# A change to a kernel

A Trainium2 kernel in raw Bass. Each change is traced through the code before it is run; then its result is given, and at the end why.

## The inputs

From the reference program:

~~~python
kernel_name = 'mk_lm_tower_d2_tok_ids256_r4_2a8898'
~~~

The reference program's inputs, by name, type and shape:

~~~text
x: int32 [128, 128]
L0_tok_emb_2: float32 [125000, 64]
L0_tok_emb_3: float32 [125000, 64]
L0_tok_emb_4: float32 [125000, 64]
L0_attn_Wq: float32 [64, 64]
L0_attn_bq: float32 [64]
L0_attn_Wk: float32 [64, 64]
L0_attn_bk: float32 [64]
L0_attn_Wv: float32 [64, 64]
L0_attn_bv: float32 [64]
L0_ffn_route_id: int32 [64]
L0_ffn_Wi: float32 [128, 64]
L0_ffn_bi: float32 [128]
L0_ffn_Wr: float32 [2, 16, 128, 128]
L0_ffn_br: float32 [2, 16, 128]
L0_ffn_Ws: float32 [2, 1, 128, 128]
L0_ffn_bs: float32 [2, 1, 128]
L0_ffn_Wo: float32 [64, 128]
L0_ffn_bo: float32 [64]
L1_attn_w_qkv: float32 [64, 192]
L1_attn_b_qkv: float32 [192]
L1_attn_norm_g: float32 [64]
L1_attn_norm_b: float32 [64]
L1_attn_w_fc1: float32 [64, 192]
L1_attn_b_fc1: float32 [192]
L1_attn_w_fc2: float32 [192, 64]
L1_attn_b_fc2: float32 [64]
L1_ffn_Wq_pk: float32 [64, 512]
L1_ffn_pk_keys: float32 [2, 64, 8, 32]
L1_ffn_Wq: float32 [64, 512]
L1_ffn_keys_table: float32 [32768, 64]
L1_ffn_values_table: float32 [32768, 64]
L1_ffn_Wo: float32 [512, 64]
~~~

## The kernel

This version passes the check below. Parts that the changes do not touch are left out, as marked.

~~~python
import numpy as np
import concourse.bass as bass
from concourse import mybir
from contextlib import ExitStack
ACT = mybir.ActivationFunctionType
ALU = mybir.AluOpType
# ... lines 7 to 12 stand in the diff
PRIME, VOCAB = 31, 125000
HID, EXPERTS, GROUP = 128, 16, 2
ROUTES = SEQS // GROUP
EXPERT_ROW = 2 * HID + 2
HEAD_DIM = 16
MLP, MLP_HALF = 192, 96
HEADS, KEYS, KEY_DIM, TOP = 8, 64, 32, 16
EPS = 1e-5
MASKED = -1e30
REPLACED = -3.0e38
STAIRS = [(0, 1, 16), (1, 1, 8), (2, 1, 5), (3, 1, 4), (4, 1, 3), (5, 3, 2), (8, 8, 1)]
PAIRS = sum(n * m for _, n, m in STAIRS)
# ... lines 25 to 30 stand in the diff
    c = np.zeros((128, C_COLS), np.float32)
    c[:, C_ID:C_ID + 128] = np.eye(128)
    c[:, C_CAUSAL:C_CAUSAL + 128] = np.triu(np.full((128, 128), MASKED), 1)
    head = np.arange(DIM) // HEAD_DIM
    c[:DIM, C_BLOCK:C_BLOCK + DIM] = np.where(head[:, None] == head[None, :], 0.0, MASKED)
    c[:, C_IOTA:C_IOTA + PAIRS] = np.arange(PAIRS)
    for n, g in enumerate(GRAMS):
        c[g - 1:, C_GRAM + n] = 1.0 / (len(GRAMS) + 1)
# ... lines 39 to 46 stand in the diff
            return ctx.enter_context(nc.sbuf_tensor(name, shape, dt))
        def pb(name):
            return ctx.enter_context(nc.psum_tensor(name, [128, 512], F32))
        def sem(name):
            return ctx.enter_context(nc.semaphore(name))
        expert_table = nc.dram_tensor("expert_table", ((EXPERTS + 1) * 128, EXPERT_ROW), F32).ap()
        C = sb("C", [128, C_COLS])
        ident = C[:, C_ID:C_ID + 128]
        causal = C[:, C_CAUSAL:C_CAUSAL + 128]
# ... lines 56 to 68 left out
        keys_sb = sb("keys_sb", [128, 4, 4, KEYS])
        wq_sb = sb("wq_sb", [DIM, HEADS * DIM])
        wo_sb = sb("wo_sb", [DIM, HEADS, DIM])
# ... lines 72 to 76 left out
        quot = sb("quot", [SEQS, 3, TOK])
        index_all = sb("index_all", [TOK, SEQS + 3, INDEX_COLS], I32)
# ... lines 79 to 89 stand in the diff
        stats = sb("stats", [TOK, 6])
# ... lines 91 to 106 left out
        probs = sb("probs", [TOK, TOK])
        rowsum = sb("rowsum", [TOK, 1])
        rsum = sb("rsum", [TOK, 1])
        probsT = sb("probsT", [TOK, TOK])
# ... lines 111 to 114 left out
        mixn = sb("mixn", [DIM, DIM])
        mixT = sb("mixT", [DIM, DIM])
        geluT = sb("geluT", [MLP_HALF, 2, TOK])
        qpkT = sb("qpkT", [128, 4, TOK])
        sims = sb("sims", [TOK, 2 * HEADS, KEYS])
        top = sb("top", [TOK, 2, 2, TOP])
        pos = sb("pos", [TOK, 2, TOP], U32)
        rest = sb("rest", [TOK, 2, KEYS])
        pairs = sb("pairs", [TOK, 2, PAIRS])
        pairs_rest = sb("pairs_rest", [TOK, PAIRS])
        best = sb("best", [TOK, TOP])
        best_pos = sb("best_pos", [TOK, TOP], U32)
        onehot = sb("onehot", [TOK, TOP, PAIRS])
        negbest = sb("negbest", [TOK, 1])
# ... lines 129 to 137 stand in the diff
        h3_cur = sb("h3_cur", [TOK, DIM])
        x4T_cur = sb("x4T_cur", [DIM, TOK])
        x4T = xnT[0:DIM, :]
        qhT = sb("qhT", [DIM, TOK])
        kvT = sb("kvT", [2 * DIM, TOK])
        v_rows = sb("v_rows", [TOK, DIM])
        b_max = sb("b_max", [TOK, 1])
        b_neg = sb("b_neg", [TOK, 1])
        b_probs = sb("b_probs", [TOK, TOK])
        b_sum = sb("b_sum", [TOK, 1])
        b_rsum = sb("b_rsum", [TOK, 1])
# ... lines 149 to 161 stand in the diff
        const_loaded = sem("const_loaded")
        consts_set = sem("consts_set")
        keys_cleared = sem("keys_cleared")
        hashed = sem("hashed")
        hashT_ready = sem("hashT_ready")
        experts_ready = sem("experts_ready")
        experts_stored = sem("experts_stored")
# ... lines 169 to 177 left out
        pT_ps_ready, pT_ready, attn_ps_ready = sem("pT_ps_ready"), sem("pT_ready"), sem("attn_ps_ready")
        hid_ps_ready, hid_ready, ffn_ps_ready = sem("hid_ps_ready"), sem("hid_ready"), sem("ffn_ps_ready")
        qkv1_ps_ready, qkv1_ready = sem("qkv1_ps_ready"), sem("qkv1_ready")
        mix_ps_ready, mixmax_ready, mix_ready = sem("mix_ps_ready"), sem("mixmax_ready"), sem("mix_ready")
        mixn_ready, mixT_ps_ready, mixT_ready = sem("mixn_ready"), sem("mixT_ps_ready"), sem("mixT_ready")
        xf_ps_ready = sem("xf_ps_ready")
        fc1_ps_ready, gelu_ready, mlp_ps_ready = sem("fc1_ps_ready"), sem("gelu_ready"), sem("mlp_ps_ready")
        qpk_ps_ready, qpk_ready = sem("qpk_ps_ready"), sem("qpk_ready")
# ... lines 186 to 198 stand in the diff
            if not isinstance(count, int):
                eng.sem_inc(held, 1)
# ... lines 201 to 207 left out
        def _(sp):
# ... lines 209 to 218 stand in the diff
                    q = h % 4
# ... lines 220 to 226 stand in the diff
            with sp.Fori(0, SEQS) as s:
                store(s)
            sp.wait_ge(out_stored, 16 * SEQS)
            sp.wait_ge(experts_stored, 16)
        @block.gpsimd
        def _(pool):
# ... lines 233 to 235 left out
            def token_rows(s, first=False):
# ... lines 237 to 240 left out
                for n, table in enumerate((emb2, emb3, emb4)):
# ... lines 242 to 267 stand in the diff
                return nc.scalar.activation(dst, src, ACT.Copy)
            def layer_std(s, n):
                wait(act, var_ready, s * LAYER_NORMS + n + 1)
                nc.scalar.activation(std[:, :], mv[:, 1:2], ACT.Sqrt, bias=eps).then_inc(std_ready, 1)
# ... lines 272 to 274 left out
            def front(s, step):
# ... lines 276 to 279 left out
                elif step == 2:
                    wait(act, qkv_ps_ready, s + 1)
                    copy(qkT[:, :, :], front_b[0:DIM, 0:2 * TOK].rearrange("p (a t) -> p a t", a=2))
                    copy(v0[:, :], front_b[:, 256:256 + DIM]).then_inc(qkv_ready, 1)
                elif step == 4:
                    wait(act, negmax_ready, s + 1)
                    nc.scalar.activation(probs[:, :], front_a[:, 128:256], ACT.Exp, bias=negmax[:, :],
# ... lines 287 to 293 stand in the diff
                    transposed(s, 1)
                elif step in (9, 10, 11):
                    n = step - 9
                    wait(act, hid_ps_ready, 3 * s + n + 1)
                    bias = {} if n == 0 else {"bias": expert_w[:, 2 * HID + n - 1:2 * HID + n]}
# ... lines 299 to 303 left out
                elif step == 15:
                    wait(act, qkv1_ps_ready, s + 1)
                    copy(kv1[:, :], front_b[:, 0:128])
                    copy(q1T[:, :], front_b[0:DIM, 128:256]).then_inc(qkv1_ready, 1)
                elif step == 17:
                    wait(act, mixmax_ready, s + 1)
                    nc.scalar.activation(mix[:, :], front_a[0:DIM, 128:128 + DIM], ACT.Exp, bias=negmax[0:DIM, :],
# ... lines 311 to 317 stand in the diff
                    wait(act, xnT_ps_ready, s * LAYER_NORMS + 4)
# ... lines 319 to 327 left out
                    transposed(s, 4)
# ... lines 329 to 392 stand in the diff
            def moments(src):
                dve.drain()
                v.bn_stats(stats[:, :], src)
                dve.drain()
# ... lines 397 to 402 left out
            def negated_max(scores, high, low, scale):
                v.reduce_max(high, scores, AX.X)
                dve.drain()
                return v.tensor_scalar(low, high, -scale, None, ALU.mult)
            def front(s, step):
# ... lines 408 to 451 left out
                elif step == 24:
                    wait(dve, mlp_ps_ready, s + 1)
                    v.tensor_tensor(mlp_sum[:, :], x3[:, :], front_b[:, 384:384 + DIM], ALU.add)
                    dve.drain()
                    v.tensor_tensor(h3[:, :], h2[:, :], mlp_sum[:, :], ALU.add)
# ... lines 457 to 467 stand in the diff
                    dve.drain()
                    for a in range(2):
# ... lines 470 to 476 stand in the diff
                        v.max(top[:, a, 0, 8:16], rest[:, a, :])
                    dve.drain()
                    for a in range(2):
# ... lines 480 to 503 stand in the diff
                    v.tensor_tensor(onehot[:, :, :], best_pos[:, :].unsqueeze(2).broadcast_to([TOK, TOP, PAIRS]),
                                    iota.unsqueeze(1).broadcast_to([TOK, TOP, PAIRS]), ALU.is_equal)
                    dve.drain()
                    v.tensor_tensor(onehot[:, :, :], onehot[:, :, :], pairs[:, 1, :].unsqueeze(1).broadcast_to([TOK, TOP, PAIRS]), ALU.mult)
                elif step == 3:
                    dve.drain()
                    with nc.allow_low_precision(reason="one row number and zeros: exact"):
                        v.tensor_reduce(row_index[:, h, :], onehot[:, :, :], AX.X, ALU.add).then_inc(index_ready, 1)
                    wait(dve, expbest_ready, n + 1)
# ... lines 513 to 523 stand in the diff
                    dve.drain()
                    v.tensor_scalar(b_norm[:, :], b_probs[:, :], b_rsum[:, :], None, ALU.mult).then_inc(b_norm_ready, 1)
# ... lines 526 to 537 stand in the diff
                    v.tensor_copy(x4T_cur[:, :], x4T_next[:, :]).then_inc(carried, 1)
                    dve.drain()
# ... lines 540 to 596 left out
            dve.drain().then_inc(experts_ready, 1)
            for step in range(FRONT_STEPS):
# ... lines 599 to 634 stand in the diff
            def transpose_norm(s, n, src):
                wait(pe, xn_ready, s * LAYER_NORMS + n + 1)
                nc.tensor.transpose(front_a[0:DIM, 0:TOK], src, ident).then_inc(xnT_ps_ready, 1)
            def front(s, step):
# ... lines 639 to 642 left out
                elif step == 2:
# ... lines 644 to 646 left out
                    mm(front_b[:, 256:256 + DIM], xnT[:, :], attn_w_sb[:, 2, :], start=True, stop=True).then_inc(qkv_ps_ready, 1)
                elif step == 3:
                    wait(pe, qkv_ready, s + 1)
# ... lines 650 to 656 stand in the diff
                elif step == 8:
# ... lines 658 to 672 left out
                elif step == 15:
                    wait(pe, xnT_ready, s * LAYER_NORMS + 3)
                    mm(front_b[:, 0:128], xnT[:, :], qkv_sb[:, DIM:3 * DIM], start=True, stop=True)
                    mm(front_b[0:DIM, 128:256], qkv_sb[:, 0:DIM], xnT[:, :], start=True, stop=True).then_inc(qkv1_ps_ready, 1)
                elif step == 16:
                    wait(pe, qkv1_ready, s + 1)
                    mm(front_a[0:DIM, 128:128 + DIM], kv1[:, 0:DIM], kv1[:, DIM:2 * DIM], start=True, stop=False)
# ... lines 680 to 686 stand in the diff
                elif step == 21:
# ... lines 688 to 699 left out
                elif step == 26:
                    wait(pe, xnT_ready, s * LAYER_NORMS + 5)
# ... lines 702 to 751 stand in the diff
                last = nc.tensor.transpose(front_a[:, 128 * n:128 * n + 128], hashes[:, n, :], ident)
# ... lines 753 to 776 stand in the diff
    a = {k: np.ascontiguousarray(v) for k, v in inputs.items()}
    def aug(w, b):
        return np.concatenate([w, b[None, :]], axis=0)
    arrays = {
# ... lines 781 to 790 left out
        "fc2": a["L1_attn_w_fc2"].reshape(2, MLP_HALF, DIM).transpose(1, 0, 2), "bfc2": a["L1_attn_b_fc2"][None, :],
# ... lines 792 to 798 stand in the diff
    args = [nc.dram_tensor(k, v.shape, mybir.dt.from_np(v.dtype), kind="ExternalInput").ap() for k, v in arrays.items()]
# ... lines 800 to 803 left out
~~~

## The check

Each version is built for the chip and then run in the instruction-level simulator with its race detector on. The run must end, and the outputs must be finite and agree with the reference within bounds. A version can fail by a data race, a semaphore race, a deadlock, NaN or inf, wrong values, a read of memory that it has not written, or a refusal by the build. The simulator fills memory that was never written with NaN and refuses most reads of bytes that still belong to an earlier tile.

## Change 1, to the kernel above

~~~diff
--- before.py
+++ after.py
@@ -7,6 +7,7 @@
 AX = mybir.AxisListType
 F32 = mybir.dt.float32
 I32 = mybir.dt.int32
+BF16 = mybir.dt.bfloat16
 U32 = mybir.dt.uint32
 SEQS, TOK, DIM = 128, 128, 64
 GRAMS = (2, 3, 4)
@@ -25,6 +26,17 @@
 STEPS = 4
 FRONT_STEPS = HEADS * STEPS
 INDEX_COLS = 4
+GATHERED = 6
+DENSE = HEADS - GATHERED
+SLOTS = KEYS * KEYS // 128
+GROUP_SLOTS = 2
+GROUP_COLS = GROUP_SLOTS * TOK
+GROUPS = SLOTS // GROUP_SLOTS
+NOT_RANKED = 64
+HEAD_A, HEAD_B = GATHERED, GATHERED + 1
+UNITS = [HEAD_B, 0, 1, 2, 3, HEAD_A, 4, 5]
+SUMS_AT = {0: 0, 1: 1, 2: 2, 3: 3, 4: 4, 6: 5}
+DIAGONALS_AT = {0: 1, 1: 2, 2: 3, 3: 4, 5: 5, 7: 0}
 C_ID, C_CAUSAL, C_BLOCK, C_IOTA, C_GRAM, C_PART, C_EPS = 0, 128, 256, 320, 320 + PAIRS, 323 + PAIRS, 324 + PAIRS
 C_COLS = 325 + PAIRS
 def constants():
@@ -39,8 +51,16 @@
     c[:, C_PART] = np.arange(128)
     c[:, C_EPS] = EPS
     return c
+def selections():
+    pair = np.arange(KEYS * KEYS)
+    m = np.zeros((2 * KEYS, KEYS * KEYS), np.float32)
+    m[pair % KEYS, pair] = 1.0
+    m[KEYS + pair // KEYS, pair] = 1.0
+    return m
+def key_numbers():
+    return np.tile(np.repeat(np.arange(KEYS, dtype=np.float32), TOP), (128, 1))
 def tower(nc, x, emb2, emb3, emb4, attn_w, wi_aug, route, wr, br, ws, bs, wo_ffn, bo, qkv_aug, norm_gb,
-          fc1_aug, fc2, bfc2, wq_pk, pk_keys, wq, kv_table, wo, const, out):
+          fc1_aug, fc2, bfc2, wq_pk, pk_keys, wq, kv_table, wo, const, sel, key_no, out):
     ctx = ExitStack()
     with ctx:
         def sb(name, shape, dt=F32):
@@ -79,11 +99,13 @@
         route_i = sb("route_i", [128, ROUTES], I32)
         route_f = sb("route_f", [128, ROUTES])
         route_ok = sb("route_ok", [128, ROUTES])
-        wr_sb = sb("wr_sb", [HID, 2, EXPERTS, HID])
+        rows = sb("rows", [TOK, GATHERED, TOP, 2 * DIM])
+        space = rows[:, :, :, :].rearrange("p h k d -> p (h k d)")
+        wr_sb = space[:, 0:2 * EXPERTS * HID].rearrange("p (l e c) -> p l e c", l=2, e=EXPERTS)
+        experts = space[:, 2 * EXPERTS * HID:2 * EXPERTS * HID + (EXPERTS + 1) * EXPERT_ROW].rearrange("p (e c) -> p e c", e=EXPERTS + 1)
         br_sb = sb("br_sb", [HID, 2, EXPERTS])
         ws_sb = sb("ws_sb", [HID, 2, HID])
         bs_sb = sb("bs_sb", [HID, 2])
-        experts = sb("experts", [HID, EXPERTS + 1, EXPERT_ROW])
         index_cur = sb("index_cur", [TOK, INDEX_COLS], I32)
         emb = sb("emb", [TOK, 3, DIM])
         expert_w = sb("expert_w", [HID, EXPERT_ROW])
@@ -129,9 +151,25 @@
         expbest = sb("expbest", [TOK, TOP])
         expsum = sb("expsum", [TOK, 1])
         rexp = sb("rexp", [TOK, 1])
-        weight = sb("weight", [TOK, HEADS, TOP])
-        row_index = sb("row_index", [TOK, HEADS, TOP], I32)
-        rows = sb("rows", [TOK, HEADS, TOP, 2 * DIM])
+        weight = sb("weight", [TOK, GATHERED, TOP])
+        row_index = sb("row_index", [TOK, GATHERED, TOP], I32)
+        table = sb("table", [128, DENSE, SLOTS, 2 * DIM])
+        sel_sb = sb("sel_sb", [2 * KEYS, SLOTS, 128])
+        sel_bf = sb("sel_bf", [2 * KEYS, SLOTS, 128], BF16)
+        key_no_f = sb("key_no_f", [TOK, KEYS, TOP])
+        key_no_bf = sb("key_no_bf", [TOK, KEYS, TOP], BF16)
+        pos_bf = sb("pos_bf", [TOK, 2, TOP], BF16)
+        rank_code = sb("rank_code", [TOK, 2, TOP], BF16)
+        selected = sb("selected", [TOK, PAIRS])
+        key_hot = sb("key_hot", [TOK, 2, KEYS, TOP], BF16)
+        key_code = sb("key_code", [TOK, 2, KEYS])
+        lnsum = sb("lnsum", [TOK, 1])
+        shift = sb("shift", [TOK, 1])
+        key_score = sb("key_score", [TOK, 2, KEYS])
+        scoreT = sb("scoreT", [2 * KEYS, DENSE, TOK])
+        codeT = sb("codeT", [2 * KEYS, DENSE, TOK], BF16)
+        pair_exp = sb("pair_exp", [128, 2, GROUP_COLS])
+        pair_weight = sb("pair_weight", [128, 2, GROUP_COLS])
         diag = sb("diag", [TOK, 2, TOP, TOK])
         h3_next = sb("h3_next", [TOK, DIM])
         x4T_next = sb("x4T_next", [DIM, TOK])
@@ -149,13 +187,16 @@
         b_norm = sb("b_norm", [TOK, TOK])
         b_probsT = sb("b_probsT", [TOK, TOK])
         headT = sb("headT", [DIM, TOK])
+        y_sum = sb("y_sum", [TOK, DIM])
         out_sb = sb("out_sb", [TOK, DIM])
         front_a, front_b = pb("front_a"), pb("front_b")
-        sim_ps = [pb("sim_ps0"), pb("sim_ps1")]
+        sim_ps = pb("sim_ps")
         kv_ps = pb("kv_ps")
-        score_ps = pb("score_ps")
+        dense_ps = pb("dense_ps")
         turn_ps = pb("turn_ps")
-        y_ps = pb("y_ps")
+        pair_ps = [pb("pair_ps0"), pb("pair_ps1")]
+        score_ps = turn_ps[:, 128:256]
+        y_ps = turn_ps[:, 0:DIM]
         loaded = sem("loaded")
         ids_loaded = sem("ids_loaded")
         experts_loaded = sem("experts_loaded")
@@ -186,13 +227,17 @@
         sim_ps_ready, sims_ready = sem("sim_ps_ready"), sem("sims_ready")
         best_ready, expbest_ready = sem("best_ready"), sem("expbest_ready")
         weight_ready, index_ready = sem("weight_ready"), sem("index_ready")
-        rows_loaded = [sem(f"rows_loaded{h}") for h in range(HEADS)]
+        rows_loaded = [sem(f"rows_loaded{h}") for h in range(GATHERED)]
         diag_ready, kv_done, qhT_ready = sem("diag_ready"), sem("kv_done"), sem("qhT_ready")
-        kvT_ready, b_scores_ready, v_ready = sem("kvT_ready"), sem("b_scores_ready"), sem("v_ready")
+        kvT_ready, v_ready, v_copied, y_added = sem("kvT_ready"), sem("v_ready"), sem("v_copied"), sem("y_added")
         b_neg_ready, b_probs_ready, b_norm_ready = sem("b_neg_ready"), sem("b_probs_ready"), sem("b_norm_ready")
         b_pT_ps_ready, b_pT_ready = sem("b_pT_ps_ready"), sem("b_pT_ready")
-        headT_ps_ready, headT_ready, y_ready = sem("headT_ps_ready"), sem("headT_ready"), sem("y_ready")
+        headT_ps_ready, headT_ready = sem("headT_ps_ready"), sem("headT_ready")
         q_ps_ready, sims_used, x4T_used = sem("q_ps_ready"), sem("sims_used"), sem("x4T_used")
+        score_code_ready, code_ps_ready, codeT_ready = sem("score_code_ready"), sem("code_ps_ready"), sem("codeT_ready")
+        pair_ps_ready, pair_exp_ready, pair_weight_ready = sem("pair_ps_ready"), sem("pair_exp_ready"), sem("pair_weight_ready")
+        dense_done, dense_set = [sem("dense_done_a"), sem("dense_done_b")], sem("dense_set")
+        tables_loaded, y_ps_ready = sem("tables_loaded"), sem("y_ps_ready")
         carried, out_ready, out_stored = sem("carried"), sem("out_ready"), sem("out_stored")
         def wait(eng, semaphore, count):
             eng.wait_ge(semaphore, count)
@@ -209,10 +254,15 @@
             sp.dma_start(C[:, :], const).then_inc(const_loaded, 16)
             sp.dma_start(ids[:, :], x).then_inc(ids_loaded, 16)
             sp.dma_start(route_i[:, :], route.partition_broadcast(128)).then_inc(ids_loaded, 16)
-            for dst, src in ((wr_sb, wr), (br_sb, br), (ws_sb, ws), (bs_sb, bs)):
-                sp.dma_start(dst[:], src).then_inc(experts_loaded, 16)
+            for dst, src in ((wr_sb, wr), (br_sb[:], br), (ws_sb[:], ws), (bs_sb[:], bs)):
+                sp.dma_start(dst, src).then_inc(experts_loaded, 16)
             for dst, src in SMALL_LOADS:
                 sp.dma_start(dst[:], src).then_inc(loaded, 16)
+            sp.dma_start(key_no_f[:, :, :], key_no.rearrange("p (k r) -> p k r", k=KEYS)).then_inc(tables_loaded, 16)
+            sp.dma_start(sel_sb[:, :, :], sel.rearrange("k (c p) -> k c p", p=128)).then_inc(tables_loaded, 16)
+            for d in range(DENSE):
+                head_table = kv_table[(GATHERED + d) * KEYS * KEYS:(GATHERED + d + 1) * KEYS * KEYS, :]
+                sp.dma_start(table[:, d, :, :], head_table.rearrange("(c p) d -> p c d", p=128)).then_inc(tables_loaded, 16)
             sp.wait_ge(keys_cleared, 1)
             for half in range(2):
                 for h in range(HEADS):
@@ -220,7 +270,7 @@
                     sp.dma_start(keys_sb[q * KEY_DIM:(q + 1) * KEY_DIM, half * 2 + h // 4, q, :],
                                  pk_keys[half, h, :, :]).then_inc(loaded, 16)
             sp.wait_ge(experts_ready, 1)
-            sp.dma_start(expert_table.rearrange("(e p) c -> p e c", p=128), experts[:]).then_inc(experts_stored, 16)
+            sp.dma_start(expert_table.rearrange("(e p) c -> p e c", p=128), experts).then_inc(experts_stored, 16)
             def store(s):
                 wait(sp, out_ready, s + 1)
                 sp.dma_start(out[bass.ds(s, 1), :, :].rearrange("a t d -> t (a d)"), out_sb[:, :]).then_inc(out_stored, 16)
@@ -242,26 +292,37 @@
                     gather(emb[:, n, :], table, index_cur[:, n:n + 1]).then_inc(emb_loaded, 16)
                 gather(expert_w[:, :], expert_table, index_cur[:, 3:4]).then_inc(expert_arrived, 16)
             def head_rows(s, h):
-                wait(pool, index_ready, s * HEADS + h + 1)
+                wait(pool, index_ready, s * GATHERED + h + 1)
                 for k in range(TOP):
                     gather(rows[:, h, k, :], kv_table, row_index[:, h, k:k + 1]).then_inc(rows_loaded[h], 16)
             pool.wait_ge(experts_stored, 16)
             token_rows(0, first=True)
             token_rows(1)
-            for h in range(HEADS):
+            for h in range(GATHERED):
                 head_rows(0, h)
             token_rows(2)
             with pool.Fori(0, SEQS - 2) as i:
-                for h in range(HEADS):
-                    wait(pool, kv_done, i * HEADS + h + 1)
+                for h in range(GATHERED):
+                    wait(pool, kv_done, i * GATHERED + h + 1)
                     head_rows(i + 1, h)
-                    if h == HEADS // 2 - 1:
+                    if h == GATHERED // 2 - 1:
                         token_rows(i + 3)
-            for h in range(HEADS):
-                wait(pool, kv_done, (SEQS - 2) * HEADS + h + 1)
+            for h in range(GATHERED):
+                wait(pool, kv_done, (SEQS - 2) * GATHERED + h + 1)
                 head_rows(SEQS - 1, h)
             pool.wait_ge(emb_loaded, 48 * (SEQS + 1))
             pool.wait_ge(expert_arrived, 16 * (SEQS + 1))
+        def dense_head(s, t):
+            return (0, s, t) if t < GROUPS else (1, s + 1, t - GROUPS)
+        def group_count(s, t):
+            return s * 2 * GROUPS + t + GROUPS + 1
+        class Kv:
+            def __init__(self, s, h):
+                if h < GATHERED:
+                    self.ps, self.done, self.count = kv_ps[:, 128 * (h % 2):128 * (h % 2) + TOK], kv_done, s * GATHERED + h + 1
+                else:
+                    d = h - GATHERED
+                    self.ps, self.done, self.count = dense_ps[:, 128 * d:128 * d + TOK], dense_done[d], s + 1
         @block.scalar
         def _(act):
             def copy(dst, src):
@@ -287,7 +348,7 @@
                                          scale=DIM ** -0.5, accum_out=rowsum[:, :]).then_inc(probs_ready, 1)
                 elif step == 5:
                     wait(act, pT_ps_ready, s + 1)
-                    copy(probsT[:, :], front_a[:, 256:384]).then_inc(pT_ready, 1)
+                    copy(probsT[:, :], front_a[:, 0:TOK]).then_inc(pT_ready, 1)
                 elif step == 7:
                     layer_std(s, 1)
                 elif step == 8:
@@ -311,7 +372,7 @@
                                          scale=HEAD_DIM ** -0.5, accum_out=rowsum[0:DIM, :]).then_inc(mix_ready, 1)
                 elif step == 18:
                     wait(act, mixT_ps_ready, s + 1)
-                    copy(mixT[:, :], front_a[0:DIM, 256:256 + DIM]).then_inc(mixT_ready, 1)
+                    copy(mixT[:, :], front_a[0:DIM, 0:DIM]).then_inc(mixT_ready, 1)
                 elif step == 20:
                     layer_std(s, 3)
                 elif step == 21:
@@ -329,64 +390,84 @@
                 elif step == 26:
                     wait(act, qpk_ps_ready, s + 1)
                     copy(qpkT[:, :, :], front_b[:, :].rearrange("p (a t) -> p a t", a=4)).then_inc(qpk_ready, 1)
-                elif step == 30:
-                    if not isinstance(s, int) or s > 0:
+                elif step in (29, 31):
+                    b = (step - 29) // 2
+                    if b == 0 and (not isinstance(s, int) or s > 0):
                         wait(act, sims_used, s)
-                    for b in range(2):
-                        wait(act, sim_ps_ready, 2 * s + b + 1)
-                        copy(sims[:, 8 * b:8 * b + 8, :], sim_ps[b][:, :].rearrange("p (a t) -> p a t", a=8)).then_inc(sims_ready, 1)
-            def select(s, h, step):
+                    wait(act, sim_ps_ready, 2 * s + b + 1)
+                    copy(sims[:, 8 * b:8 * b + 8, :], sim_ps[:, :].rearrange("p (a t) -> p a t", a=8)).then_inc(sims_ready, 1)
+            def select(s, u, step):
+                h = UNITS[u]
                 if step == 1:
-                    wait(act, best_ready, s * HEADS + h + 1)
-                    nc.scalar.activation(expbest[:, :], best[:, :], ACT.Exp, bias=negbest[:, :],
-                                         accum_out=expsum[:, :]).then_inc(expbest_ready, 1)
+                    wait(act, best_ready, s * HEADS + u + 1)
+                    last = nc.scalar.activation(expbest[:, :], best[:, :], ACT.Exp, bias=negbest[:, :],
+                                                accum_out=expsum[:, :])
+                    if h >= GATHERED:
+                        act.drain()
+                        last = nc.scalar.activation(lnsum[:, :], expsum[:, :], ACT.Ln)
+                    last.then_inc(expbest_ready, 1)
+                elif step == 3 and h >= GATHERED:
+                    wait(act, code_ps_ready, s * DENSE + (h == HEAD_A) + 1)
+                    copy(scoreT[:, h - GATHERED, :], sim_ps[:, 0:TOK])
+                    copy(codeT[:, h - GATHERED, :], sim_ps[:, TOK:2 * TOK]).then_inc(codeT_ready, 1)
+            def dense(s, t):
+                wait(act, pair_ps_ready, group_count(s, t))
+                nc.scalar.activation(pair_exp[:, t % 2, :], pair_ps[t % 2][:, 0:GROUP_COLS], ACT.Exp).then_inc(pair_exp_ready, 1)
             def diagonals(s, h, step, steps=STEPS):
                 if step == 0:
-                    wait(act, weight_ready, s * HEADS + h + 1)
+                    wait(act, weight_ready, s * GATHERED + h + 1)
                 for k in range(TOP // steps * step, TOP // steps * (step + 1)):
                     last = nc.scalar.activation(diag[:, h % 2, k, :], ident, ACT.Copy, scale=weight[:, h, k:k + 1])
                 if step == steps - 1:
                     last.then_inc(diag_ready, 1)
-            def back(s, h, step, last_seq=False):
-                n = s * HEADS + h
+            def back(s, u, step, last_seq=False):
+                n = s * HEADS + u
+                kv = Kv(s, UNITS[u])
                 if step == 0:
-                    wait(act, kv_done, n + 1)
-                    copy(kvT[:, :], kv_ps[:, 128 * (h % 2):128 * (h % 2) + TOK])
+                    wait(act, kv.done, kv.count)
                     wait(act, q_ps_ready, n + 1)
+                    copy(kvT[:, :], kv.ps)
                     copy(qhT[:, :], turn_ps[0:DIM, 384:512]).then_inc(kvT_ready, 1)
                 elif step == 1:
                     wait(act, v_ready, n + 1)
-                    copy(v_rows[:, :], turn_ps[:, 0:DIM])
+                    copy(v_rows[:, :], turn_ps[:, DIM:2 * DIM]).then_inc(v_copied, 1)
                     wait(act, b_neg_ready, n + 1)
-                    nc.scalar.activation(b_probs[:, :], score_ps[:, 0:TOK], ACT.Exp, bias=b_neg[:, :],
+                    nc.scalar.activation(b_probs[:, :], score_ps, ACT.Exp, bias=b_neg[:, :],
                                          scale=DIM ** -0.5, accum_out=b_sum[:, :]).then_inc(b_probs_ready, 1)
-                if h + 2 < HEADS:
-                    diagonals(s, h + 2, step)
-                elif not last_seq:
-                    diagonals(s + 1, h + 2 - HEADS, step)
+                if u in DIAGONALS_AT:
+                    h = DIAGONALS_AT[u]
+                    if h > 0:
+                        diagonals(s, h, step)
+                    elif not last_seq:
+                        diagonals(s + 1, h, step)
             act.wait_ge(const_loaded, 16)
             act.wait_ge(loaded, N_LOADED)
             for step in range(FRONT_STEPS):
                 front(0, step)
-            for h in range(HEADS):
+            for u in range(HEADS):
                 for step in range(STEPS):
-                    front(1, h * STEPS + step)
-                    select(0, h, step)
-            for h in range(2):
-                diagonals(0, h, 0, steps=1)
+                    front(1, u * STEPS + step)
+                    select(0, u, step)
+            diagonals(0, 0, 0, steps=1)
+            for t in range(GROUPS, 2 * GROUPS):
+                dense(-1, t)
             with act.Fori(0, SEQS - 2) as i:
-                for h in range(HEADS):
+                for u in range(HEADS):
                     for step in range(STEPS):
-                        front(i + 2, h * STEPS + step)
-                        select(i + 1, h, step)
-                        back(i, h, step)
-            for h in range(HEADS):
+                        front(i + 2, u * STEPS + step)
+                        dense(i, u * STEPS + step)
+                        back(i, u, step)
+                        select(i + 1, u, step)
+            for u in range(HEADS):
                 for step in range(STEPS):
-                    select(SEQS - 1, h, step)
-                    back(SEQS - 2, h, step)
-            for h in range(HEADS):
+                    dense(SEQS - 2, u * STEPS + step)
+                    back(SEQS - 2, u, step)
+                    select(SEQS - 1, u, step)
+            for u in range(HEADS):
                 for step in range(STEPS):
-                    back(SEQS - 1, h, step, last_seq=True)
+                    if u * STEPS + step < GROUPS:
+                        dense(SEQS - 1, u * STEPS + step)
+                    back(SEQS - 1, u, step, last_seq=True)
         @block.vector
         def _(dve):
             v = nc.vector
@@ -457,11 +538,16 @@
                     moments(h3[:, :])
                 elif step == 25:
                     normalize(s, 4, h3[:, :], xn[:, :])
-            def select(s, h, step):
-                n = s * HEADS + h
+            def dense(s, t):
+                wait(dve, pair_exp_ready, group_count(s, t))
+                v.scalar_tensor_tensor(pair_weight[:, t % 2, :], pair_ps[t % 2][:, GROUP_COLS:2 * GROUP_COLS],
+                                       float(-NOT_RANKED), pair_exp[:, t % 2, :], ALU.is_lt, ALU.mult).then_inc(pair_weight_ready, 1)
+            def select(s, u, step):
+                n = s * HEADS + u
+                h = UNITS[u]
                 part = [sims[:, h, :], sims[:, HEADS + h, :]]
                 if step == 0:
-                    if h == 0:
+                    if u == 0:
                         wait(dve, sims_ready, 2 * s + 2)
                     for a in range(2):
                         v.max(top[:, a, 0, 0:8], part[a])
@@ -470,7 +556,7 @@
                         v.max_index(pos[:, a, 0:8], top[:, a, 0, 0:8], part[a])
                     for a in range(2):
                         last = v.match_replace(rest[:, a, :], top[:, a, 0, 0:8], part[a], REPLACED)
-                    if h == HEADS - 1:
+                    if u == HEADS - 1:
                         last.then_inc(sims_used, 1)
                     dve.drain()
                     for a in range(2):
@@ -480,24 +566,35 @@
                         v.max_index(pos[:, a, 8:16], top[:, a, 0, 8:16], rest[:, a, :])
                 elif step == 1:
                     dve.drain()
-                    v.tensor_scalar(top[:, 0, 1, :], pos[:, 0, :], float(h * KEYS * KEYS), None, ALU.add)
-                    v.tensor_scalar(top[:, 1, 1, :], pos[:, 1, :], float(KEYS), None, ALU.mult)
-                    dve.drain()
+                    sums = 1
+                    if h < GATHERED:
+                        sums = 2
+                        v.tensor_scalar(top[:, 0, 1, :], pos[:, 0, :], float(h * KEYS * KEYS), None, ALU.add)
+                        v.tensor_scalar(top[:, 1, 1, :], pos[:, 1, :], float(KEYS), None, ALU.mult)
+                        dve.drain()
+                    else:
+                        v.tensor_copy(pos_bf[:, :, :], pos[:, :, :])
                     at = 0
                     for i0, ni, nj in STAIRS:
-                        v.tensor_tensor(pairs[:, :, at:at + ni * nj].rearrange("p a (i j) -> p a i j", i=ni),
-                                        top[:, 0, :, i0:i0 + ni].unsqueeze(3).broadcast_to([TOK, 2, ni, nj]),
-                                        top[:, 1, :, 0:nj].unsqueeze(2).broadcast_to([TOK, 2, ni, nj]), ALU.add)
+                        v.tensor_tensor(pairs[:, 0:sums, at:at + ni * nj].rearrange("p a (i j) -> p a i j", i=ni),
+                                        top[:, 0, 0:sums, i0:i0 + ni].unsqueeze(3).broadcast_to([TOK, sums, ni, nj]),
+                                        top[:, 1, 0:sums, 0:nj].unsqueeze(2).broadcast_to([TOK, sums, ni, nj]), ALU.add)
                         at += ni * nj
                     dve.drain()
                     v.max(best[:, 0:8], pairs[:, 0, :])
                     dve.drain()
                     v.tensor_scalar(negbest[:, :], best[:, 0:1], -1.0, None, ALU.mult)
-                    v.max_index(best_pos[:, 0:8], best[:, 0:8], pairs[:, 0, :])
+                    if h < GATHERED:
+                        v.max_index(best_pos[:, 0:8], best[:, 0:8], pairs[:, 0, :])
                     v.match_replace(pairs_rest[:, :], best[:, 0:8], pairs[:, 0, :], REPLACED)
                     dve.drain()
                     v.max(best[:, 8:16], pairs_rest[:, :]).then_inc(best_ready, 1)
-                elif step == 2:
+                elif h < GATHERED:
+                    select_rows(s, h, n, step)
+                else:
+                    select_codes(s, h, n, step)
+            def select_rows(s, h, n, step):
+                if step == 2:
                     dve.drain()
                     v.max_index(best_pos[:, 8:16], best[:, 8:16], pairs_rest[:, :])
                     dve.drain()
@@ -513,11 +610,45 @@
                     v.reciprocal(rexp[:, :], expsum[:, :])
                     dve.drain()
                     v.tensor_scalar(weight[:, h, :], expbest[:, :], rexp[:, :], None, ALU.mult).then_inc(weight_ready, 1)
-            def back(s, h, step):
-                n = s * HEADS + h
+            def select_codes(s, h, n, step):
+                if step == 2:
+                    dve.drain()
+                    v.match_replace(pairs[:, 0, :], best[:, 8:16], pairs_rest[:, :], REPLACED)
+                    dve.drain()
+                    v.tensor_scalar(selected[:, :], pairs[:, 0, :], REPLACED, -1.0, ALU.is_equal, ALU.mult)
+                    dve.drain()
+                    at = 0
+                    for i0, ni, nj in STAIRS:
+                        with nc.allow_low_precision(reason="counts up to 16: exact"):
+                            v.tensor_reduce(rank_code[:, 0, i0:i0 + ni], selected[:, at:at + ni * nj].rearrange("p (i j) -> p i j", i=ni),
+                                            AX.X, ALU.add)
+                        at += ni * nj
+                    v.tensor_tensor(key_hot[:, :, :, :], pos_bf[:, :, :].unsqueeze(2).broadcast_to([TOK, 2, KEYS, TOP]),
+                                    key_no_bf[:, :, :].unsqueeze(1).broadcast_to([TOK, 2, KEYS, TOP]), ALU.is_equal)
+                    dve.drain()
+                    v.tensor_tensor(key_hot[:, :, :, :], key_hot[:, :, :, :],
+                                    rank_code[:, :, :].unsqueeze(2).broadcast_to([TOK, 2, KEYS, TOP]), ALU.mult)
+                elif step == 3:
+                    dve.drain()
+                    v.tensor_reduce(key_code[:, :, :], key_hot[:, :, :, :], AX.X, ALU.add)
+                    wait(dve, expbest_ready, n + 1)
+                    v.tensor_tensor(shift[:, :], negbest[:, :], lnsum[:, :], ALU.subtract)
+                    dve.drain()
+                    v.tensor_scalar(key_score[:, 0, :], sims[:, h, :], shift[:, :], None, ALU.add)
+                    v.tensor_copy(key_score[:, 1, :], sims[:, HEADS + h, :])
+                    dve.drain().then_inc(score_code_ready, 1)
+            def add_head(s, u):
+                wait(dve, y_ps_ready, s * HEADS + u + 1)
+                if u == HEADS - 1:
+                    dve.drain()
+                    v.tensor_tensor(out_sb[:, :], y_sum[:, :], y_ps, ALU.add).then_inc(out_ready, 1)
+                else:
+                    v.tensor_tensor(y_sum[:, :], h3_cur[:, :] if u == 0 else y_sum[:, :], y_ps, ALU.add).then_inc(y_added, 1)
+            def back(s, u, step):
+                n = s * HEADS + u
                 if step == 1:
-                    wait(dve, b_scores_ready, n + 1)
-                    negated_max(score_ps[:, 0:TOK], b_max[:, :], b_neg[:, :], DIM ** -0.5).then_inc(b_neg_ready, 1)
+                    wait(dve, v_copied, n + 1)
+                    negated_max(score_ps, b_max[:, :], b_neg[:, :], DIM ** -0.5).then_inc(b_neg_ready, 1)
                 elif step == 2:
                     wait(dve, b_probs_ready, n + 1)
                     v.reciprocal(b_rsum[:, :], b_sum[:, :])
@@ -526,12 +657,10 @@
                 elif step == 3:
                     wait(dve, b_pT_ps_ready, n + 1)
                     v.tensor_copy(b_probsT[:, :], turn_ps[:, 128:256]).then_inc(b_pT_ready, 1)
-            def back_end(s, h):
-                wait(dve, headT_ps_ready, s * HEADS + h + 1)
+            def back_end(s, u):
+                wait(dve, headT_ps_ready, s * HEADS + u + 1)
                 v.tensor_copy(headT[:, :], turn_ps[0:DIM, 256:384]).then_inc(headT_ready, 1)
-            def finish(s):
-                wait(dve, y_ready, s + 1)
-                v.tensor_tensor(out_sb[:, :], h3_cur[:, :], y_ps[:, 0:DIM], ALU.add).then_inc(out_ready, 1)
+                add_head(s, u)
             def carry(first=False):
                 if not first:
                     v.tensor_copy(h3_cur[:, :], h3_next[:, :])
@@ -599,36 +728,45 @@
                 front(0, step)
             dve.wait_ge(qpk_ps_ready, 1)
             carry(first=True)
-            for h in range(HEADS):
+            dve.wait_ge(tables_loaded, 16 * (2 + DENSE))
+            v.tensor_copy(key_no_bf[:], key_no_f[:])
+            v.tensor_copy(sel_bf[:], sel_sb[:])
+            for r in range(TOP):
+                v.memset(rank_code[:, 1, r:r + 1], float(r - NOT_RANKED))
+            dve.drain().then_inc(dense_set, 1)
+            for u in range(HEADS):
                 for step in range(STEPS):
-                    front(1, h * STEPS + step)
-                    select(0, h, step)
+                    front(1, u * STEPS + step)
+                    select(0, u, step)
             dve.wait_ge(qpk_ps_ready, 2)
             carry()
+            for t in range(GROUPS, 2 * GROUPS):
+                dense(-1, t)
             with dve.Fori(0, SEQS - 2) as i:
-                for h in range(HEADS):
+                for u in range(HEADS):
                     for step in range(STEPS):
-                        front(i + 2, h * STEPS + step)
-                        back(i, h, step)
-                        select(i + 1, h, step)
-                    back_end(i, h)
-                finish(i)
+                        front(i + 2, u * STEPS + step)
+                        back(i, u, step)
+                        select(i + 1, u, step)
+                        dense(i, u * STEPS + step)
+                    back_end(i, u)
                 wait(dve, qpk_ps_ready, i + 3)
                 wait(dve, out_stored, 16 * i + 16)
                 carry()
-            for h in range(HEADS):
+            for u in range(HEADS):
                 for step in range(STEPS):
-                    back(SEQS - 2, h, step)
-                    select(SEQS - 1, h, step)
-                back_end(SEQS - 2, h)
-            finish(SEQS - 2)
+                    back(SEQS - 2, u, step)
+                    select(SEQS - 1, u, step)
+                    dense(SEQS - 2, u * STEPS + step)
+                back_end(SEQS - 2, u)
             dve.wait_ge(out_stored, 16 * (SEQS - 1))
             carry()
-            for h in range(HEADS):
+            for u in range(HEADS):
                 for step in range(STEPS):
-                    back(SEQS - 1, h, step)
-                back_end(SEQS - 1, h)
-            finish(SEQS - 1)
+                    back(SEQS - 1, u, step)
+                    if u * STEPS + step < GROUPS:
+                        dense(SEQS - 1, u * STEPS + step)
+                back_end(SEQS - 1, u)
         @block.tensor
         def _(pe):
             mm = nc.tensor.matmul
@@ -650,7 +788,7 @@
                     mm(front_a[:, 128:256], qkT[:, 0, :], qkT[:, 1, :], start=True, stop=True).then_inc(scores_ready, 1)
                 elif step == 5:
                     wait(pe, probs_ready, s + 1)
-                    nc.tensor.transpose(front_a[:, 256:384], probs[:, :], ident).then_inc(pT_ps_ready, 1)
+                    nc.tensor.transpose(front_a[:, 0:TOK], probs[:, :], ident).then_inc(pT_ps_ready, 1)
                 elif step == 6:
                     wait(pe, pT_ready, s + 1)
                     mm(front_b[:, 384:384 + DIM], probsT[:, :], v0[:, :], start=True, stop=True).then_inc(attn_ps_ready, 1)
@@ -680,7 +818,7 @@
                     mm(front_a[0:DIM, 128:128 + DIM], ident[0:DIM, 0:DIM], block_mask, start=False, stop=True).then_inc(mix_ps_ready, 1)
                 elif step == 18:
                     wait(pe, mixn_ready, s + 1)
-                    nc.tensor.transpose(front_a[0:DIM, 256:256 + DIM], mixn[:, :], ident[0:DIM, 0:DIM]).then_inc(mixT_ps_ready, 1)
+                    nc.tensor.transpose(front_a[0:DIM, 0:DIM], mixn[:, :], ident[0:DIM, 0:DIM]).then_inc(mixT_ps_ready, 1)
                 elif step == 19:
                     wait(pe, mixT_ready, s + 1)
                     mm(front_a[:, 384:384 + DIM], q1T[:, :], mixT[:, :], start=True, stop=True).then_inc(xf_ps_ready, 1)
@@ -702,50 +840,82 @@
                     for c in range(4):
                         last = mm(front_b[:, 128 * c:128 * c + 128], wq_pk_sb[:, 128 * c:128 * c + 128], xnT[0:DIM, :], start=True, stop=True)
                     last.then_inc(qpk_ps_ready, 1)
-                elif step == 27:
-                    wait(pe, qpk_ready, s + 1)
-                    for b in range(2):
-                        for c in range(2):
-                            last = mm(sim_ps[b][:, 256 * c:256 * c + 256], qpkT[:, 2 * b + c, :],
-                                      keys_sb[:, 2 * b + c, :, :].rearrange("p a k -> p (a k)"), start=True, stop=True)
-                        last.then_inc(sim_ps_ready, 1)
+                elif step in (27, 30):
+                    b = (step - 27) // 3
+                    if b == 0:
+                        wait(pe, qpk_ready, s + 1)
+                        if not isinstance(s, int) or s > 0:
+                            wait(pe, codeT_ready, s * DENSE)
+                    else:
+                        wait(pe, sims_ready, 2 * s + 1)
+                    for c in range(2):
+                        last = mm(sim_ps[:, 256 * c:256 * c + 256], qpkT[:, 2 * b + c, :],
+                                  keys_sb[:, 2 * b + c, :, :].rearrange("p a k -> p (a k)"), start=True, stop=True)
+                    last.then_inc(sim_ps_ready, 1)
+            def select(s, u, step):
+                h = UNITS[u]
+                if step == 3 and h >= GATHERED:
+                    wait(pe, score_code_ready, s * DENSE + (h == HEAD_A) + 1)
+                    nc.tensor.transpose(sim_ps[:, 0:TOK], key_score[:, :, :].rearrange("p a k -> p (a k)"), ident)
+                    nc.tensor.transpose(sim_ps[:, TOK:2 * TOK], key_code[:, :, :].rearrange("p a k -> p (a k)"), ident).then_inc(code_ps_ready, 1)
+            def dense_pairs(s, t):
+                d, seq, g = dense_head(s, t)
+                if g == 0:
+                    wait(pe, codeT_ready, seq * DENSE + (d == 0) + 1)
+                for c in range(GROUP_SLOTS):
+                    mm(pair_ps[t % 2][:, c * TOK:(c + 1) * TOK], sel_sb[:, g * GROUP_SLOTS + c, :], scoreT[:, d, :],
+                       start=True, stop=True)
+                for c in range(GROUP_SLOTS):
+                    last = mm(pair_ps[t % 2][:, GROUP_COLS + c * TOK:GROUP_COLS + (c + 1) * TOK], sel_bf[:, g * GROUP_SLOTS + c, :],
+                              codeT[:, d, :], start=True, stop=True)
+                last.then_inc(pair_ps_ready, 1)
+            def dense_sum(s, t):
+                d, seq, g = dense_head(s, t)
+                wait(pe, pair_weight_ready, group_count(s, t))
+                for c in range(GROUP_SLOTS):
+                    last = mm(dense_ps[:, 128 * d:128 * d + TOK], table[:, d, g * GROUP_SLOTS + c, :],
+                              pair_weight[:, t % 2, c * TOK:(c + 1) * TOK],
+                              start=(g == 0 and c == 0), stop=(g == GROUPS - 1 and c == GROUP_SLOTS - 1))
+                if g == GROUPS - 1:
+                    last.then_inc(dense_done[d], 1)
+            def dense_sum_before(s, t):
+                if t > 0:
+                    dense_sum(s, t - 1)
+                else:
+                    dense_sum(s - 1, 2 * GROUPS - 1)
             def weighted_sum(s, h, first, count):
-                n = s * HEADS + h
                 if first == 0:
-                    wait(pe, diag_ready, n + 1)
+                    wait(pe, diag_ready, s * GATHERED + h + 1)
                     wait(pe, rows_loaded[h], 16 * TOP * s + 16 * TOP)
                 for k in range(first, first + count):
                     last = mm(kv_ps[:, 128 * (h % 2):128 * (h % 2) + TOK], rows[:, h, k, :], diag[:, h % 2, k, :],
                               start=(k == 0), stop=(k == TOP - 1))
                 if first + count == TOP:
                     last.then_inc(kv_done, 1)
-            def back(s, h, step, last_seq=False):
-                n = s * HEADS + h
+            def back(s, u, step):
+                n = s * HEADS + u
+                h = UNITS[u]
                 if step == 0:
-                    if h == 0:
+                    if u == 0:
                         wait(pe, carried, s + 1)
+                    else:
+                        wait(pe, y_added, s * (HEADS - 1) + u)
                     mm(turn_ps[0:DIM, 384:512], wq_sb[:, h * DIM:(h + 1) * DIM], x4T_cur[:, :], start=True, stop=True).then_inc(q_ps_ready, 1)
                     wait(pe, kvT_ready, n + 1)
-                    nc.tensor.transpose(turn_ps[:, 0:DIM], kvT[DIM:2 * DIM, :], ident[DIM:2 * DIM, DIM:2 * DIM]).then_inc(v_ready, 1)
-                    mm(score_ps[:, 0:TOK], qhT[:, :], kvT[0:DIM, :], start=True, stop=False)
-                    mm(score_ps[:, 0:TOK], ident, causal, start=False, stop=True).then_inc(b_scores_ready, 1)
+                    nc.tensor.transpose(turn_ps[:, 0:2 * DIM], kvT[:, :], ident)
+                    mm(score_ps, qhT[:, :], kvT[0:DIM, :], start=True, stop=False)
+                    mm(score_ps, ident, causal, start=False, stop=True).then_inc(v_ready, 1)
                 elif step == 2:
                     wait(pe, b_norm_ready, n + 1)
                     nc.tensor.transpose(turn_ps[:, 128:256], b_norm[:, :], ident).then_inc(b_pT_ps_ready, 1)
                 elif step == 3:
                     wait(pe, b_pT_ready, n + 1)
                     mm(turn_ps[0:DIM, 256:384], v_rows[:, :], b_probsT[:, :], start=True, stop=True).then_inc(headT_ps_ready, 1)
-                if step in (1, 2):
-                    half = (step - 1) * TOP // 2
-                    if h + 1 < HEADS:
-                        weighted_sum(s, h + 1, half, TOP // 2)
-                    elif not last_seq:
-                        weighted_sum(s + 1, 0, half, TOP // 2)
-            def back_end(s, h):
-                wait(pe, headT_ready, s * HEADS + h + 1)
-                last = mm(y_ps[:, 0:DIM], headT[:, :], wo_sb[:, h, :], start=(h == 0), stop=(h == HEADS - 1))
-                if h == HEADS - 1:
-                    last.then_inc(y_ready, 1)
+                if step in (1, 2) and u in SUMS_AT:
+                    weighted_sum(s, SUMS_AT[u], (step - 1) * TOP // 2, TOP // 2)
+            def back_end(s, u):
+                wait(pe, headT_ready, s * HEADS + u + 1)
+                mm(y_ps, headT[:, :], wo_sb[:, UNITS[u], :], start=True, stop=True).then_inc(y_ps_ready, 1)
             pe.wait_ge(const_loaded, 16)
             pe.wait_ge(hashed, 1)
             for n in range(3):
@@ -753,24 +923,51 @@
             last.then_inc(hashT_ready, 1)
             pe.wait_ge(loaded, N_LOADED)
             pe.wait_ge(consts_set, 1)
-            for s in range(2):
-                for step in range(FRONT_STEPS):
-                    front(s, step)
-            weighted_sum(0, 0, 0, TOP)
+            for step in range(FRONT_STEPS):
+                front(0, step)
+            for u in range(HEADS):
+                for step in range(STEPS):
+                    front(1, u * STEPS + step)
+                    select(0, u, step)
+            pe.wait_ge(dense_set, 1)
+            pe.wait_ge(tables_loaded, 16 * (2 + DENSE))
+            for t in range(GROUPS, 2 * GROUPS):
+                dense_pairs(-1, t)
+                if t > GROUPS:
+                    dense_sum_before(-1, t)
             with pe.Fori(0, SEQS - 2) as i:
-                for h in range(HEADS):
+                for u in range(HEADS):
                     for step in range(STEPS):
-                        front(i + 2, h * STEPS + step)
-                        back(i, h, step)
-                    back_end(i, h)
-            for h in range(HEADS):
+                        front(i + 2, u * STEPS + step)
+                        dense_pairs(i, u * STEPS + step)
+                        if u == step == 0:
+                            dense_sum_before(i, 0)
+                        back(i, u, step)
+                        select(i + 1, u, step)
+                        if u + step > 0:
+                            dense_sum_before(i, u * STEPS + step)
+                    back_end(i, u)
+            for u in range(HEADS):
                 for step in range(STEPS):
-                    back(SEQS - 2, h, step)
-                back_end(SEQS - 2, h)
-            for h in range(HEADS):
+                    dense_pairs(SEQS - 2, u * STEPS + step)
+                    if u == step == 0:
+                        dense_sum_before(SEQS - 2, 0)
+                    back(SEQS - 2, u, step)
+                    select(SEQS - 1, u, step)
+                    if u + step > 0:
+                        dense_sum_before(SEQS - 2, u * STEPS + step)
+                back_end(SEQS - 2, u)
+            for u in range(HEADS):
                 for step in range(STEPS):
-                    back(SEQS - 1, h, step, last_seq=True)
-                back_end(SEQS - 1, h)
+                    t = u * STEPS + step
+                    if t < GROUPS:
+                        dense_pairs(SEQS - 1, t)
+                    if t == 0:
+                        dense_sum_before(SEQS - 1, 0)
+                    back(SEQS - 1, u, step)
+                    if 0 < t <= GROUPS:
+                        dense_sum_before(SEQS - 1, t)
+                back_end(SEQS - 1, u)
 def kernel(**inputs):
     import concourse.bacc as _bacc
     from concourse.bass_utils import run_bass_kernel_spmd as _run
@@ -792,7 +989,7 @@
         "wq_pk": a["L1_ffn_Wq_pk"], "pk_keys": a["L1_ffn_pk_keys"].transpose(0, 2, 3, 1), "wq": a["L1_ffn_Wq"],
         "kv_table": np.concatenate([a["L1_ffn_keys_table"], a["L1_ffn_values_table"]], axis=1),
         "wo": a["L1_ffn_Wo"].reshape(HEADS, DIM, DIM).transpose(1, 0, 2),
-        "const": constants(),
+        "const": constants(), "sel": selections(), "key_no": key_numbers(),
     }
     arrays = {f"in_{k}": np.ascontiguousarray(v) for k, v in arrays.items()}
     nc = _bacc.Bacc("TRN2", target_bir_lowering=False, num_devices=1)
~~~

### Trace

1. Hunks in order.
 - BF16 and unit tables are added: GATHERED=6, DENSE=2, SLOTS=32, GROUPS=16, UNITS, SUMS_AT, DIAGONALS_AT.
 - Host arrays `sel` and `key_no` are added.
 - `wr_sb` and `experts` become views of `rows`, which now has 6 heads.
 - New SBUF: `table`, `sel_sb/bf`, `key_hot`, `scoreT`, `codeT`, `pair_exp`, `pair_weight` and small tiles.
 - PSUM becomes one `sim_ps`, plus `dense_ps` and `pair_ps[2]`; `score_ps` and `y_ps` move into `turn_ps`.
 - Semaphores change to match. SP loads the tables. Pool gathers 6 heads.
 - ACT, DVE and PE get `dense` work; `select` gets a code path; `finish` becomes `add_head`.
 - `front_a` transposes move to column 0. PE interleaves front(1) with select(0).

2. Space. PSUM holds front_a, front_b, sim_ps, kv_ps, dense_ps, turn_ps and two pair_ps: 8 banks, the full count. SBUF gains about 73 KiB (table 32, sel_sb 16, sel_bf 8, the rest small) and loses about 49 (rows 16, wr_sb 16, experts 17). The visible total is near 180 KiB against about 208; some declarations are left out.

3. Is the alias safe? wr takes 4096 floats and experts 17*258=4386, together 8482 of 12288. Gathers into `rows` follow `pool.wait_ge(experts_stored, 16)`, whose DMA follows `experts_ready`, set by a DVE drain after the expert arithmetic. The last readers are done.

4. Unit order. kv_done counts heads 0..5 as s*6+h+1. Sums run at u=0,1,2,3,4,6; reads are at u=1,2,3,4,6,7 (UNITS 0,1,2,3,4,5). Each head is summed one unit or more before its read. The kv_ps bank is written in steps 1 and 2, after PE's `wait(pe, kvT_ready, n + 1)` in step 0, so ACT's read never overlaps.
 Diag slots: head 2 at u=1 overwrites head 0's slot after ACT waited kv_done of head 0 at u=1. Head 5 at u=5 overwrites head 3's, waited at u=4. Next head 0 at u=7 overwrites head 4's, waited at u=6. diag_ready order is 0, 1..5, 0, matching s*6+h+1.
 `weight` and `row_index` for head h are rewritten at u of select(i+1), after the back waits covering that head's sum; head 5 is summed at u=6 and rewritten at u=7 step 3.

5. Can dense_ps be read by ACT while PE writes its other columns? The Trainium skill on PSUM says any two engines in one bank and quadrant collide, even at disjoint columns.
 u=0 (HEAD_B, d=1): PE runs `dense_sum_before(i, 0)`, i.e. sum(i-1,31), then back step 0, then stops at kvT_ready; the next sum is t=1.
 u=5 (HEAD_A, t=20): dense_done[0] was met at t=16, and PE still writes d=1 at t=17..19. ACT, however, now also waits `wait(act, q_ps_ready, n + 1)` before `copy(kvT[:, :], kv.ps)`. The q matmul follows sum(i,18), and the skill on TensorE says matmuls complete in order. PE then stops at kvT_ready. The moved wait closes this.
 Accumulation: d=0 (g 0..15) finishes before d=1's start=True clears the bank's bits; the groups never interleave.

6. turn_ps now holds y 0:64, v 64:128, scores 128:256, headT 256:384 and q 384:512 in one bank. Sequence:
 - q, then ACT copies, then kvT_ready.
 - The transpose of all of kvT writes 0:128, which includes y. The scores follow, then v_ready.
 - ACT copies v and sets v_copied; DVE takes the max; b_neg lets ACT run Exp; b_norm_ready lets PE transpose.
 - DVE copies; headT matmul; DVE copies; y matmul; DVE adds.
 Is the old y consumed before the next q? `wait(pe, y_added, s * (HEADS - 1) + u)` counts seven increments per sequence. At u=0, `carried` follows the out_sb add. Every access alternates by semaphore.

7. pair buffers. group_count(-1,16)=1, (-1,31)=16, (0,0)=17, (127,15)=4096: contiguous. dense_pairs(t) rewrites pair_ps[t%2] after dense_sum(t-2), which waited pair_weight_ready, itself after DVE read the bank and after pair_exp. At t=0 the earlier user is t=30, summed at t=31. pair_exp and pair_weight reuse are ordered through pair_ps_ready(t), behind the same sum. The prologue does sums 16..30, and the loop's t=0 does 31. The last sequence does pairs 0..15 and sums at t=1..16.

8. sim_ps. Step 27 waits `codeT_ready, s * DENSE`; step 30 waits half 0's copy; sims is overwritten after sims_used, set at u=7 after HEAD_A's key_score read at u=5. Does the transpose at t=3 race ACT's step 31 copy? score_code_ready follows DVE's wait on sims_ready 2s+2. Does the transpose at t=23 race the code copy of t=3? dense_pairs at t=16 waits codeT_ready seq*2+1. In the prologue there is no such wait, but DVE's expbest wait at u=4 orders it behind ACT's earlier copy. The same wait orders the rewrite of key_code behind PE's earlier transpose.
 scoreT[0] is read at t<16 and rewritten at t=23; scoreT[1] is read at t>=16 and rewritten at t=3 of the next pass.

9. Deadlock. Orders per t: PE front, pairs, back, select, sum(t-1); ACT front, dense, back, select; DVE front, back, select, dense.
 At t=3: DVE back needs PE's step 2 transpose, issued at t=2. PE's headT needs DVE's copy. PE select needs DVE's step 3, which needs ACT's step 1. ACT select needs the PE transposes. DVE dense needs ACT dense(3), before its back. back_end follows.
 At t=1, ACT back needs b_neg from DVE back, which precedes DVE select; DVE then needs only pair_exp, issued before ACT's back. No cycle appears. Prologue front(1,29) needs sims_used 1 from t=28.

10. Values. Pair = pos0 + 64*pos1, as in `selections` (pair % KEYS, KEYS + pair // KEYS) and the slot layout. The code is -count_i + (r-64), below -64 exactly when r < count_i. Unranked half 0 gives at least -64; unranked half 1 gives at least -16. Selected pairs in a stair row form a prefix barring ties, so counts suffice. All codes are small integers, exact in bf16. Exponent: k0 - best - ln(sum) + k1, at most 0 up to rounding, so no overflow. `selected` compares with the REPLACED written by both match_replace calls: 16 marks.

11. Legality and drains. The reduce into bf16 sits under `allow_low_precision`; key_code is fp32. scalar_tensor_tensor has one PSUM input. Both code matmul operands are bf16. `act.drain()` separates Exp's accumulator from Ln. The y_sum read-after-write has drains between units (negated_max). sel_bf and key_no_bf are cast after tables_loaded, and PE waits dense_set. rank_code half 1 is set by memset.

12. front_a at column 0: step 5 writes after PE waited for the xnT copy before qkv; the next transpose there follows pT_ready. mixT likewise follows mixT_ready. The xnT copy lines are partly left out.

13. Weighing. No fault was found. The riskiest access is ACT's read of dense_ps at u=5 beside PE sums, closed by the moved `q_ps_ready` wait and PE's kvT_ready wait. Residual risk lies in left-out lines and the unsummed SBUF total. The forecast is a pass.

Verdict before the run: it passes the check (chance of passing: 82 in 100).

### Result

The version passed the check.

## Why change 1 passed

A near version deadlocked:

~~~text
DeadlockException: Deadlock detected!
simulate(): machine quiescent with 5 timeline(s) still parked — deadlock:
  Core 0: ACT waits for DVE, DVE waits for ACT.
  The program has branches, so an instruction said to be still to come may never run.
  Core 0: ACT is stuck at I-1359 (EventSemaphore, just before kernel.py:403): best_ready (Sem147) is 8 and must be >= 9. DVE I-3047 (Max, kernel.py:591) would add 1, but comes 19 instructions after I-3028, where DVE is stuck; 15 more instructions would add to it.
[cut]
~~~

From that version to this one:

~~~diff
--- before.py
+++ after.py
@@ -457,11 +457,11 @@
                         front(i + 2, u * STEPS + step)
                         dense(i, u * STEPS + step)
+                        back(i, u, step)
                         select(i + 1, u, step)
-                        back(i, u, step)
             for u in range(HEADS):
                 for step in range(STEPS):
                     dense(SEQS - 2, u * STEPS + step)
+                    back(SEQS - 2, u, step)
                     select(SEQS - 1, u, step)
-                    back(SEQS - 2, u, step)
             for u in range(HEADS):
                 for step in range(STEPS):
~~~

Every engine runs its own stream, so a cycle of waits can close wherever two engines order the same work differently. In the near version it closed at step 1 of a unit.

DVE runs `back(i, u, step)` before `select(i + 1, u, step)`. Its back starts with `wait(dve, v_copied, n + 1)`, and only its later select gives `best_ready`. ACT gives `v_copied` in its own back, and its select begins with `wait(act, best_ready, s * HEADS + u + 1)`.

The passing version keeps `back(i, u, step)` ahead of `select(i + 1, u, step)` on ACT as well. The v copy is therefore issued before ACT can park on `best_ready`.

The near version has select first. In the first trip (i = 0, u = 0, step 1) ACT waits for 1 * 8 + 0 + 1 = 9. The prologue's `select(0, u, step)` gave 8, exactly the message's "is 8 and must be >= 9". The Max that would add 1 comes 19 instructions after the point where DVE is stuck. The printed part of the message does not name DVE's wait, but its count does: on the path of HEAD_B, with seven entries in `STAIRS`, that Max is the 19th instruction after `wait(dve, v_copied, n + 1)`. The epilogue loop for `SEQS - 2` was swapped in the same way; it was not reached in that run.

The deciding rule comes from the code and the message: a wait must not precede, on its own queue, the increment that its producer needs.

On a chip. No chip run of this version is shown, and a pass in the simulator leaves that open.

The trace in hindsight. Step 9 decided it: it lists back before select on both ACT and DVE and finds no cycle. At t=1 it names only the `b_neg` and `pair_exp` edges. The critical edge, `v_copied`, stands only in step 6, so the line that mattered was passed without being marked.

Step 9 has one false statement: "Orders per t: PE front, pairs, back, select, sum(t-1)". At t=0 the code runs `dense_sum_before(i, 0)` before `back`, as step 5 itself says; the conclusion is unharmed.

Step 13 ranks `dense_ps` as riskiest, while the near version broke on wait order.

Steps 2 and 12 leaned on left-out lines. The pass settles the space total and, for the simulator, the `front_a` order.

To carry over. When a change interleaves two pipelined stages on several engines, compare the stage order on each pair of engines: a stage that waits for another engine must not be placed ahead of the stage whose increment that engine needs first.
